# A change to a kernel

A Trainium2 kernel in raw Bass. Each change is traced through the code before it is run; then its result is given, and at the end why.

## The inputs

From the reference program:

~~~python
kernel_name = 'mk_gnn_resnorm_d4_gnn_r32_d251a2'
~~~

The reference program's inputs, by name, type and shape:

~~~text
x: float32 [3125, 128]
src: int32 [103125]
dst: int32 [103125]
edge_attr_13: float32 [103125, 13]
edge_type_64: int32 [103125]
edge_weight1: float32 [103125, 1]
L0_gnn_W: float32 [128, 128]
L0_gnn_att_src: float32 [4, 32]
L0_gnn_att_dst: float32 [4, 32]
L0_gnn_W_edge: float32 [13, 128]
L0_gnn_att_edge: float32 [4, 32]
L0_gnn_bias: float32 [128]
L0_gnn_ln_gamma: float32 [128]
L0_gnn_ln_beta: float32 [128]
L1_gnn_weight: float32 [8, 128, 128]
L1_gnn_w_comp: float32 [64, 8]
L1_gnn_h_bias: float32 [128]
L1_gnn_loop_weight: float32 [128, 128]
L2_gnn_Wq1: float32 [128, 128]
L2_gnn_bq1: float32 [128]
L2_gnn_Wk1: float32 [128, 128]
L2_gnn_bk1: float32 [128]
L2_gnn_Wv1: float32 [128, 128]
L2_gnn_bv1: float32 [128]
L2_gnn_Ws1: float32 [128, 128]
L2_gnn_bs1: float32 [128]
L2_gnn_Wq2: float32 [128, 128]
L2_gnn_bq2: float32 [128]
L2_gnn_Wk2: float32 [128, 128]
L2_gnn_bk2: float32 [128]
L2_gnn_Wv2: float32 [128, 128]
L2_gnn_bv2: float32 [128]
L2_gnn_Ws2: float32 [128, 128]
L2_gnn_bs2: float32 [128]
L3_gnn_W1: float32 [128, 128]
L3_gnn_b1: float32 [128]
L3_gnn_W2: float32 [128, 128]
L3_gnn_b2: float32 [128]
~~~

## The kernel

This version passes the check below. Parts that the changes do not touch are left out, as marked.

~~~python
from contextlib import ExitStack
import concourse.bass as bass
from concourse import mybir
ALU = mybir.AluOpType
ACT = mybir.ActivationFunctionType
AX = mybir.AxisListType
F32 = mybir.dt.float32
I32 = mybir.dt.int32
F16 = mybir.dt.float16
N = 3125
E = 103125
D = 128
BN = 121
NB = 26
NP = NB * BN
T = 33
CH = 128 * T
MORE = E // CH
SMAX = NB + MORE + 2
BIG = 1.0e30
BATCH = [list(range(g, min(g + 4, T))) for g in range(0, T, 4)]
NG = len(BATCH)
EPS = 1e-5
SLOTS = 64
PAIRS = (BN + 1) // 2
CB = 9
BANKS = -(-PAIRS // CB)
HI = 4
HBANKS = -(-NB // HI)
NT = -(-E // 128)
# ... lines 31 to 37 stand in the diff
    def clear():
        nc.clear_and_free_semaphores(own)
        nc.all_engine_barrier()
    ctx.callback(clear)
    def sem(n):
        own.append(nc.alloc_semaphore(name=name + n))
        return own[-1]
    return sem
def layernorm(nc, dve, act_sem, dve_sem, y, mean, var, tmp, count):
    inv = 1.0 / D
    nc.vector.tensor_reduce(mean[:], y[:], AX.X, ALU.add)
    dve.drain()
    nc.vector.tensor_scalar(mean[:], mean[:], inv, None, ALU.mult)
    dve.drain()
    nc.vector.tensor_tensor(y[:], y[:], mean[:].unsqueeze(2).broadcast_to([BN, NB, D]), ALU.subtract)
    dve.drain()
    nc.vector.tensor_tensor(tmp[:], y[:], y[:], ALU.mult)
    dve.drain()
    nc.vector.tensor_reduce(var[:], tmp[:], AX.X, ALU.add)
    dve.drain()
    nc.vector.tensor_scalar(var[:], var[:], inv, EPS, ALU.mult, ALU.add).then_inc(dve_sem, 1)
    dve.wait_ge(act_sem, count)
    nc.vector.reciprocal(var[:], var[:])
    dve.drain()
    nc.vector.tensor_tensor(y[:], y[:], var[:].unsqueeze(2).broadcast_to([BN, NB, D]), ALU.mult)
    dve.drain()
def build(nc, a, out):
    with ExitStack() as top:
        def keep(name, shape, dt=F32):
            return top.enter_context(nc.sbuf_tensor(name, shape, dt))
        X = keep("X", [BN, NB, D])
        RES = keep("RES", [BN, NB, 152])
        Q = keep("Q", [BN, NB, D])
        SKIP = keep("SKIP", [BN, NB, D])
        eye = keep("eye", [128, 128])
        iota = keep("iota", [128, 128])
        pidx = keep("pidx", [128, 1])
        base_t = keep("base_t", [128, SMAX])
        off_t = keep("off_t", [128, SMAX])
        neg_t = keep("neg_t", [128, SMAX])
        keep_t = keep("keep_t", [128, SMAX])
        steps_i = keep("steps_i", [1, 2 * SMAX + 2], I32)
        cnt1 = keep("cnt1", [BN, NB])
        deg = keep("deg", [BN, NB])
        more_i = keep("more_i", [1, 1], I32)
        wide_i = keep("wide_i", [1, 1], I32)
# ... lines 84 to 110 left out
        with ExitStack() as ctx:
            g["dense"] = (ctx.enter_context(nc.sbuf_tensor("kT", [D, NP], F32)),
                          ctx.enter_context(nc.sbuf_tensor("qT", [D, NP], F32)),
                          ctx.enter_context(nc.sbuf_tensor("VAL", [BN, NB, D + 1], F32)))
# ... lines 115 to 121 left out
def plan_steps(nc, a, X, eye, iota, pidx, base_t, off_t, neg_t, keep_t, steps_i):
    PF = E // 128 + 1
    with ExitStack() as ctx:
        sb = lambda n, s, dt=F32: ctx.enter_context(nc.sbuf_tensor(n, s, dt))
        sem = phase_semaphores(nc, ctx, "plan")
        dsti = sb("dsti", [128, PF], I32)
# ... lines 128 to 140 left out
        ps = ctx.enter_context(nc.psum_tensor("ps_plan", [128, 512], F32))
        ps2 = ctx.enter_context(nc.psum_tensor("ps_plan2", [128, 512], F32))
        loaded, counted, summed, ready, spread = (sem(n) for n in ("loaded", "counted", "summed", "ready", "spread"))
# ... lines 144 to 153 left out
        def _(dve):
# ... lines 155 to 163 left out
            dve.wait_ge(summed, 1)
# ... lines 165 to 168 left out
            nc.vector.tensor_tensor(big1[:], cnt[:].unsqueeze(2).broadcast_to([1, NB, MORE]),
                                    ch[:].unsqueeze(1).broadcast_to([1, NB, MORE]), ALU.is_gt)
# ... lines 171 to 177 left out
            nc.vector.tensor_tensor(past[:], endn[:].unsqueeze(1).broadcast_to([1, SMAX, NB]),
                                    iota[0:1, 0:SMAX].unsqueeze(2).broadcast_to([1, SMAX, NB]), ALU.is_le)
            dve.drain()
            nc.vector.tensor_reduce(row[:, 0, :], past[:], AX.X, ALU.add)
            for k, v in ((1, cnt), (2, nst)):
                nc.vector.tensor_tensor(prod[:], past[:], v[:].unsqueeze(1).broadcast_to([1, SMAX, NB]), ALU.mult)
# ... lines 184 to 221 left out
        def _(pe):
            pe.wait_ge(counted, 1)
            nc.tensor.matmul(ps[0:1, 0:NB + 1], ones[:, 0:1], part[:], start=True, stop=True).then_inc(summed, 1)
            pe.wait_ge(ready, 1)
            nc.tensor.matmul(ps2[:, 0:3 * SMAX], ones[0:1, :], row[:, 3:6, :], start=True, stop=True).then_inc(spread, 1)
def project(g, name, weights, table, kind, scale=1.0, source=None):
# ... lines 228 to 230 left out
    width = table.shape[1]
    with ExitStack() as ctx:
        sb = lambda n, s, dt=F32: ctx.enter_context(nc.sbuf_tensor(name + n, s, dt))
        sem = phase_semaphores(nc, ctx, name)
        if kind == "copy":
            stored = sem("stored")
            block = ctx.enter_context(nc.Block())
            @block.sync
            def _(sp):
                sp.dma_start(table.rearrange("(b p) f -> p b f", p=BN), source[:, :, 0:D]).then_inc(stored, 16)
# ... lines 241 to 248 left out
        psT = ctx.enter_context(nc.psum_tensor(name + "psT", [128, 2, 512], F32))
        psY = ctx.enter_context(nc.psum_tensor(name + "psY", [128, 2, 512], F32))
        loaded, turned, copied, made, used, stored, rooted = (
            sem(n) for n in ("loaded", "turned", "copied", "made", "used", "stored", "rooted"))
# ... lines 253 to 255 left out
        def _(sp):
            for i, (wn, bn) in enumerate(weights):
# ... lines 258 to 260 left out
            if kind == "gat":
                for i, n in enumerate(("L0_gnn_att_src", "L0_gnn_att_dst")):
# ... lines 263 to 266 left out
            sp.dma_start(table.rearrange("(b p) f -> p b f", p=BN), rows[:]).then_inc(stored, 16)
            sp.wait_ge(stored, 16)
        @block.tensor
        def _(pe):
            pe.wait_ge(loaded, 16 * n_loads)
            for b in range(NB + 1):
# ... lines 273 to 276 left out
                if b >= 1:
# ... lines 278 to 281 left out
                    nc.tensor.matmul(psY[0:BN, c % 2, 0:W], xT[:, c % 2, :], w[:], start=True, stop=True).then_inc(made, 1)
        @block.scalar
        def _(act):
            for b in range(NB):
                act.wait_ge(turned, b + 1)
                if b >= 2:
                    act.wait_ge(made, b - 1)
                nc.scalar.copy(xT[:, b % 2, :], psT[:, b % 2, 0:BN]).then_inc(copied, 1)
        @block.vector
        def _(dve):
            dve.wait_ge(loaded, 16 * n_loads)
            for b in range(NB):
                dve.wait_ge(made, b + 1)
# ... lines 295 to 305 left out
            if kind == "gat":
                h = rows[:, :, 4:4 + D]
                for i in range(2):
                    nc.vector.tensor_tensor(tmp[:], h, att[:, i:i + 1, :].broadcast_to([BN, NB, D]), ALU.mult)
# ... lines 310 to 319 left out
def load_edges(sp, a, buf, what, e, loaded):
    if what == "dst_p":
        w = a[what][bass.ds(e, CH + 2)]
# ... lines 323 to 332 left out
def load_steps(sp, g, a, buffers, loaded, done):
# ... lines 334 to 338 left out
    with sp.Fori(1, g["n_steps"](sp)) as s:
        for sem, each in done:
            sp.wait_ge(sem, s * each)
        issue(s)
def attention_pass(g, name, table, width, H, gat):
    nc, a, RES, Q = (g[k] for k in ("nc", "a", "RES", "Q"))
    C = D // H
# ... lines 346 to 348 left out
    GW = fo + 1 + extra
    NC = D + 2 * H + 1 + extra
    QW = 4 if gat else D
    with ExitStack() as ctx:
        sb = lambda n, s, dt=F32: ctx.enter_context(nc.sbuf_tensor(name + n, s, dt))
        sem = phase_semaphores(nc, ctx, name)
        G = sb("G", [128, 2, T, GW])
# ... lines 356 to 359 left out
        OT = sb("OT", [BN, CH])
        O = sb("O", [128, T, BN])
# ... lines 362 to 371 left out
        TI = sb("TI", [128, 6, H])
        TS = sb("TS", [H, 6, 128])
        UV = sb("UV", [H, 2, 128])
        LR = sb("LR", [H, 2, 128])
# ... lines 376 to 386 left out
        psQ = ctx.enter_context(nc.psum_tensor(name + "psQ", [128, 3, 512], F32))
        psA = ctx.enter_context(nc.psum_tensor(name + "psA", [128, 512], F32))
        psT = ctx.enter_context(nc.psum_tensor(name + "psT", [128, 2, 512], F32))
        psB = ctx.enter_context(nc.psum_tensor(name + "psB", [128, 512], F32))
        names = ("waited", "rows_wanted", "scores_made", "edges_in", "edges_used", "slots_free", "spread_ready", "spread_free", "targets_ready", "ends_ready",
                 "ends_turned", "carry_ready", "carry_turned", "diff_ready", "weights_done", "values_ready",
                 "sums_done", "sums_free", "merge_ready", "merge_done", "pe_waited", "consts", "squared", "one_set")
        S = {n: sem(n) for n in names}
        gathered = [[sem(f"gathered{u}{b}") for b in range(NG)] for u in range(2)]
        sources_in = [sem(f"sources_in{u}") for u in range(2)]
# ... lines 397 to 399 left out
        def _(sp):
            if gat:
                sp.dma_start(wed[:].rearrange("p a f -> p (a f)"), a["L0_gnn_W_edge"].rearrange("a f -> (a f)").partition_broadcast(128)).then_inc(S["consts"], 16)
                sp.dma_start(atte[:], a["L0_gnn_att_edge"].rearrange("h c -> (h c)").partition_broadcast(128)).then_inc(S["consts"], 16)
# ... lines 404 to 409 left out
            with sp.Fori(0, g["n_pairs"](sp)) as i:
                for u in range(2):
# ... lines 412 to 415 left out
                    sp.sem_inc(S["waited"], 1)
# ... lines 417 to 419 left out
                    sp.sem_inc(S["waited"], 1)
# ... lines 421 to 423 left out
        def _(pool):
            with pool.Fori(0, g["n_pairs"](pool)) as i:
                for u in range(2):
                    pool.wait_ge(sources_in[u], i * 16 + 16)
                    for b, tiles in enumerate(BATCH):
                        pool.wait_ge(S["slots_free"], (i * 2 + u) * NG + (b + 1))
                        pool.sem_inc(S["rows_wanted"], 1)
                        for t in tiles:
                            nc.gpsimd.indirect_dma_start(
                                out=G[:, u, t, 0:width], out_offset=None, in_=table,
                                in_offset=bass.IndirectOffsetOnAxis(ap=src[:, u, t:t + 1], axis=0)).then_inc(gathered[u][b], 16)
        @block.tensor
        def _(pe):
            pe.sem_inc(S["slots_free"], 2 * NG)
            with pe.Fori(0, g["n_pairs"](pe)) as i:
                for u in range(2):
# ... lines 440 to 442 left out
                    onehot = OT[:].rearrange("d (p t) -> d t p", t=T)
                    if gat:
                        pe.wait_ge(S["spread_free"], s + 1)
                        for t in range(T):
                            mmi = nc.tensor.matmul(psQ[:, u, t * QW:(t + 1) * QW], onehot[:, t, :],
                                                   Q[:, bass.ds(blk, 1), 0:QW].rearrange("p a f -> p (a f)"), start=True, stop=True)
                        mmi.then_inc(S["spread_ready"], 1)
                    for b, tiles in enumerate(BATCH if not gat else ()):
                        pe.wait_ge(S["spread_free"], s * NG + b + 1)
                        for j, t in enumerate(tiles):
                            mmi = nc.tensor.matmul(psQ[:, b % 3, j * QW:(j + 1) * QW], onehot[:, t, :],
# ... lines 454 to 456 left out
                    for k in range(6):
                        mmi = nc.tensor.transpose(psT[0:H, k // 4, (k % 4) * 128:(k % 4 + 1) * 128], TI[:, k, :], g["eye"][:])
# ... lines 459 to 461 left out
                    for k in range(2):
                        mmi = nc.tensor.transpose(psB[:, k * H:(k + 1) * H], LR[:, k, :], g["eye"][0:H, 0:H])
                    mmi.then_inc(S["carry_turned"], 1)
                    pe.wait_ge(S["sums_free"], s + 1)
                    for b, tiles in enumerate(BATCH):
                        pe.wait_ge(S["values_ready"], s * NG + b + 1)
                        for t in tiles:
                            mmi = nc.tensor.matmul(psA[0:BN, 0:NC], O[:, t, :], G[:, u, t, vo:vo + NC],
# ... lines 470 to 474 left out
                    pe.sem_inc(S["slots_free"], 1)
# ... lines 476 to 494 left out
        def _(dve):
# ... lines 496 to 540 left out
            with dve.Fori(0, g["n_pairs"](dve)) as i:
                for u in range(2):
# ... lines 543 to 545 left out
                    for b, tiles in enumerate(BATCH):
                        n = len(tiles)
                        t0, t1 = tiles[0], tiles[-1] + 1
# ... lines 549 to 598 left out
                    for b, tiles in enumerate(BATCH):
                        t0, t1 = tiles[0], tiles[-1] + 1
                        v = G[:, u, t0:t1, vo:vo + D].rearrange("p t (h c) -> p t h c", h=H)
                        V.tensor_tensor(v, v, bc(G[:, u, t0:t1, wo:wo + H].unsqueeze(3), [128, t1 - t0, H, C]), ALU.mult).then_inc(S["values_ready"], 1)
                    prepare(s + 1, 1 - u)
                    for b, tiles in enumerate(BATCH):
                        dve.wait_ge(S["slots_free"], s * NG + (2 * NG + b + 1))
# ... lines 606 to 616 left out
                    V.tensor_tensor(mm[:, 0:2 * H].rearrange("p (k h) -> p k h", k=2), mm[:, 0:2 * H].rearrange("p (k h) -> p k h", k=2),
                                    bc(ST[:, D + H:D + 2 * H].unsqueeze(1), [BN, 2, H]), ALU.subtract).then_inc(S["merge_ready"], 1)
# ... lines 619 to 631 left out
def count_neighbours(g):
# ... lines 633 to 637 left out
    with ExitStack() as ctx:
        sb = lambda n, s, dt=F32: ctx.enter_context(nc.sbuf_tensor("cn" + n, s, dt))
        sem = phase_semaphores(nc, ctx, "cn")
# ... lines 641 to 655 left out
        L = sb("L", [128, 2, PAIRS, BN], F16)
        K = sb("K", [128, 2, PAIRS, 2 * NB], F16)
        CO = sb("CO", [BN, 2, NB, BN])
        ps = ctx.enter_context(nc.psum_tensor("cnps", [128, BANKS, 512], F32))
        psT = ctx.enter_context(nc.psum_tensor("cnpsT", [128, 512], F32))
        S = {n: sem(n) for n in ("ready", "totalled", "summed", "started", "paired", "starts_known", "tabled", "turned", "turned_out",
                                 "places_ready", "blocks_ready", "counted", "copied", "waited")}
        stored = [sem(f"stored{u}") for u in range(2)]
        fetched = [sem(f"fetched{k}") for k in range(len(groups))]
        block = ctx.enter_context(nc.Block())
        @block.gpsimd
        def _(pool):
            pool.wait_ge(S["starts_known"], 1)
            src_flat = a["src_p"].rearrange("(e a) -> e a", a=1)
            for k, blocks in enumerate(groups):
                for b in blocks:
                    for h in range(2):
                        nc.gpsimd.indirect_dma_start(
                            out=raw[:, b, h, :], out_offset=None, in_=src_flat,
                            in_offset=bass.IndirectOffsetOnAxis(ap=startp[:, b, h:h + 1], axis=0)).then_inc(fetched[k], 16)
        @block.vector
        def _(dve):
# ... lines 678 to 698 left out
            V.tensor_tensor(cum[:, 2, :], cum[:, 1, :], cum[:, 0, :], ALU.subtract).then_inc(S["summed"], 1)
# ... lines 700 to 710 left out
            for k, blocks in enumerate(groups):
# ... lines 712 to 714 left out
                V.tensor_tensor(v, iota[0:PAIRS, 0:SLOTS].unsqueeze(1).unsqueeze(1).broadcast_to(shape),
                                degp[:, b0:b0 + n, :].unsqueeze(3).broadcast_to(shape), ALU.is_lt)
# ... lines 717 to 731 left out
            dve.sem_inc(S["counted"], 2 * BANKS)
            dve.sem_inc(S["copied"], BANKS)
            for u in range(2):
                dve.sem_inc(stored[u], 16)
            dve.wait_ge(S["turned_out"], len(groups))
            with dve.Fori(0, NB // 2) as i:
                for u in range(2):
                    dve.wait_ge(S["counted"], (i * 2 + u) * BANKS + BANKS)
                    for c, pairs in enumerate(chunks):
                        p0, n = pairs[0], len(pairs)
                        lb, hb = (LH[:, bass.ds(i * 2 + u, 1), k, p0:p0 + n].rearrange("p a n -> p (a n)") for k in range(2))
                        V.tensor_tensor(K[:, u, p0:p0 + n, :], ioh[:].unsqueeze(1).broadcast_to([128, n, 2 * NB]),
                                        hb.unsqueeze(2).broadcast_to([128, n, 2 * NB]), ALU.is_equal).then_inc(S["blocks_ready"], 1)
                        V.tensor_tensor(L[:, u, p0:p0 + n, :], iol[:].unsqueeze(1).broadcast_to([128, n, BN]),
                                        lb.unsqueeze(2).broadcast_to([128, n, BN]), ALU.is_equal).then_inc(S["places_ready"], 1)
        @block.tensor
        def _(pe):
# ... lines 749 to 751 left out
            pe.wait_ge(S["summed"], 1)
# ... lines 753 to 755 left out
            for h in range(2):
# ... lines 757 to 759 left out
                mmi = nc.tensor.matmul(psT[0:n, h * 64 + NB:h * 64 + 2 * NB], pick, deg[:], start=True, stop=True)
            mmi.then_inc(S["paired"], 1)
            for k, blocks in enumerate(groups):
# ... lines 763 to 765 left out
                for i, b in enumerate(blocks):
                    for h, x in enumerate((lo, hi)):
                        mmi = nc.tensor.transpose(psT[:, (2 * i + h) * PAIRS:(2 * i + h + 1) * PAIRS],
                                                  x[:, b].rearrange("p a j -> p (a j)"), eye[0:PAIRS, 0:PAIRS])
                mmi.then_inc(S["turned"], 1)
            with pe.Fori(0, NB // 2) as i:
                for u in range(2):
                    for c, pairs in enumerate(chunks):
# ... lines 774 to 777 left out
                        for j, p in enumerate(pairs):
                            mmi = nc.tensor.matmul(ps[0:BN, c, j * 2 * NB:(j + 1) * 2 * NB], L[:, u, p, :], K[:, u, p, :],
                                                   start=True, stop=True)
                        mmi.then_inc(S["counted"], 1)
        @block.scalar
        def _(act):
            for k, blocks in enumerate(groups):
# ... lines 785 to 788 left out
            with act.Fori(0, NB // 2) as i:
                for u in range(2):
                    act.wait_ge(stored[u], i * 16 + 16)
                    for c, pairs in enumerate(chunks):
# ... lines 793 to 798 left out
        def _(sp):
            with sp.Fori(0, NB // 2) as i:
                for u in range(2):
                    sp.wait_ge(S["copied"], (i * 2 + u) * BANKS + 2 * BANKS)
                    sp.sem_inc(S["waited"], 1)
                    sp.dma_start(counts[bass.ds(i * 2 + u, 1)].rearrange("a l n -> (a l) n"),
# ... lines 805 to 807 left out
def count_neighbours_any(g):
    nc, a, counts, iota = (g[k] for k in ("nc", "a", "counts", "iota"))
    banks = [list(range(h, min(h + HI, NB))) for h in range(0, NB, HI)]
    with ExitStack() as ctx:
        sb = lambda n, s, dt=F32: ctx.enter_context(nc.sbuf_tensor("ca" + n, s, dt))
        sem = phase_semaphores(nc, ctx, "ca")
        src = sb("src", [128, T], I32)
        dst = sb("dst", [128, T], I32)
# ... lines 816 to 820 left out
        L = sb("L", [128, BN], F16)
        K = sb("K", [128, NP], F16)
        acc = sb("acc", [BN, NP])
        ps = ctx.enter_context(nc.psum_tensor("caps", [128, HBANKS, 512], F32))
        S = {n: sem(n) for n in ("keys_in", "waited", "edges_in", "hot", "counted", "added", "stored")}
# ... lines 826 to 829 left out
        def _(sp):
            sp.dma_start(keys[:], a["keys"].partition_broadcast(128)).then_inc(S["keys_in"], 16)
            sp.sem_inc(S["added"], 1)
            n = steps(sp)
            with sp.If(n > 0), sp.Fori(0, n) as s:
                e = sp.value_load(g["steps_i"][0:1, bass.ds(s + SMAX, 1)], min_val=0, max_val=E)
                blk = sp.value_load(g["steps_i"][0:1, bass.ds(s, 1)], min_val=0, max_val=NB - 1)
                sp.wait_ge(S["added"], s + 1)
                sp.sem_inc(S["waited"], 1)
                sp.dma_start(src[:], a["src_p"][bass.ds(e, CH)].rearrange("(p t) -> p t", p=128)).then_inc(S["edges_in"], 16)
                sp.dma_start(dst[:], a["dst_p"][bass.ds(e + 1, CH)].rearrange("(p t) -> p t", p=128)).then_inc(S["edges_in"], 16)
                sp.wait_ge(S["added"], s + 2)
                sp.sem_inc(S["waited"], 1)
                sp.dma_start(counts[bass.ds(blk, 1)].rearrange("a l n -> (a l) n"), acc[:]).then_inc(S["stored"], 16)
                sp.wait_ge(S["stored"], s * 16 + 16)
                sp.sem_inc(S["edges_in"], 1)
        @block.vector
        def _(dve):
# ... lines 848 to 853 left out
            with dve.If(n > 0), dve.Fori(0, n) as s:
                sc = bass.ds(s, 1)
# ... lines 856 to 881 left out
                for k, his in enumerate(banks):
                    c = slice(his[0] * BN, (his[-1] + 1) * BN)
# ... lines 884 to 886 left out
                V.memset(out_of[:], 0.0).then_inc(S["added"], 1)
        @block.tensor
        def _(pe):
            n = steps(pe)
            with pe.If(n > 0), pe.Fori(0, n) as s:
                for t in range(T):
                    pe.wait_ge(S["hot"], s * T + t + 1)
                    for k, his in enumerate(banks):
                        mmi = nc.tensor.matmul(ps[0:BN, k, 0:len(his) * BN], L[:], K[:, his[0] * BN:(his[-1] + 1) * BN],
                                               start=(t == 0), stop=(t == T - 1))
                    mmi.then_inc(S["counted"], 1)
def dense_sum(g, name):
    nc, RES, SKIP, counts = (g[k] for k in ("nc", "RES", "SKIP", "counts"))
    with ExitStack() as ctx:
        sem = phase_semaphores(nc, ctx, name)
        C = ctx.enter_context(nc.sbuf_tensor(name + "C", [BN, 2, NB, BN], F32))
        ps = ctx.enter_context(nc.psum_tensor(name + "ps", [128, 2, 512], F32))
        S = {n: sem(n) for n in ("waited", "summed", "taken")}
        counts_in = [sem(f"counts_in{u}") for u in range(2)]
        block = ctx.enter_context(nc.Block())
        @block.sync
        def _(sp):
            with sp.Fori(0, NB // 2) as i:
                for u in range(2):
                    sp.wait_ge(S["summed"], i * 2 + u + 1)
                    sp.sem_inc(S["waited"], 1)
                    sp.dma_start(C[:, u].rearrange("p h d -> p (h d)"),
                                 counts[bass.ds(i * 2 + u, 1)].rearrange("a l n -> (a l) n")).then_inc(counts_in[u], 16)
        @block.tensor
        def _(pe):
            pe.sem_inc(S["summed"], 2)
            with pe.Fori(0, NB // 2) as i:
                for u in range(2):
                    pe.wait_ge(counts_in[u], i * 16 + 16)
                    pe.wait_ge(S["taken"], i * 2 + u + 1)
                    for h in range(NB):
                        mmi = nc.tensor.matmul(ps[0:BN, u, 0:D], C[:, u, h, :], SKIP[:, h, :], start=(h == 0), stop=(h == NB - 1))
                    mmi.then_inc(S["summed"], 1)
        @block.vector
        def _(dve):
            dve.sem_inc(S["taken"], 2)
            with dve.Fori(0, NB // 2) as i:
                for u in range(2):
                    dve.wait_ge(S["summed"], i * 2 + u + 3)
                    nc.vector.tensor_copy(RES[:, bass.ds(i * 2 + u, 1), 0:D].rearrange("p a f -> p (a f)"),
                                          ps[0:BN, u, 0:D]).then_inc(S["taken"], 1)
            dve.drain()
def tile_tables(g):
    nc, a, eye, wide_i = (g[k] for k in ("nc", "a", "eye", "wide_i"))
    with ExitStack() as ctx:
        sb = lambda n, s, dt=F32: ctx.enter_context(nc.sbuf_tensor("tt" + n, s, dt))
        sem = phase_semaphores(nc, ctx, "tt")
        dst = sb("dst", [128, NT], I32)
        first = sb("first", [128, NT], I32)
        w = sb("w", [128, NT])
        real = sb("real", [128, NT])
        top = sb("top", [128, 1])
        one = sb("one", [1, 1])
        ps = ctx.enter_context(nc.psum_tensor("ttps", [128, 512], F32))
        loaded, reduced, turned = (sem(n) for n in ("loaded", "reduced", "turned"))
        block = ctx.enter_context(nc.Block())
        @block.sync
        def _(sp):
            sp.dma_start(dst[:], a["dst_cols"]).then_inc(loaded, 16)
            sp.dma_start(first[:], a["dst_cols"][0, :].partition_broadcast(128)).then_inc(loaded, 16)
        @block.vector
        def _(dve):
            V = nc.vector
            dve.wait_ge(loaded, 32)
            node_in_window(nc, w, dst, first)
            dve.drain()
            V.tensor_scalar(real[:], w[:], float(2 * NP), None, ALU.is_lt)
            dve.drain()
            V.tensor_tensor(w[:], w[:], real[:], ALU.mult)
            dve.drain()
            V.tensor_reduce(top[:], w[:], AX.X, ALU.max).then_inc(reduced, 1)
            dve.wait_ge(turned, 1)
            V.tensor_reduce(one[:], ps[0:1, 0:128], AX.X, ALU.max)
            dve.drain()
            V.tensor_scalar(wide_i[:], one[:], float(WIN), None, ALU.is_ge)
            dve.drain()
        @block.tensor
        def _(pe):
            pe.wait_ge(reduced, 1)
            nc.tensor.matmul(ps[0:1, 0:128], top[:], eye[:], start=True, stop=True).then_inc(turned, 1)
def node_in_window(nc, w, dst, first):
    v = lambda x: x[:, 0:NT].rearrange("p (g t) -> p g t", t=GT)
    for tiles in TB:
        t0, n = tiles[0], len(tiles)
        nc.vector.tensor_tensor(v(w)[:, :, t0:t0 + n], v(dst)[:, :, t0:t0 + n],
                                v(first)[:, :, t0:t0 + 1].broadcast_to([128, NT // GT, n]), ALU.subtract)
def relation_tiles(g, name, table):
    nc, a, RES, X, iota, eye = (g[k] for k in ("nc", "a", "RES", "X", "iota", "eye"))
    NBAS = 8
    NGR = NT // GT
    with ExitStack() as ctx:
# ... lines 983 to 989 stand in the diff
        wgt = sb("wgt", [128, NT + GT])
# ... lines 991 to 997 stand in the diff
        bases = sb("bases", [D, NBAS, D])
# ... lines 999 to 1016 stand in the diff
                sp.dma_start(dst_, src_).then_inc(S["consts"], 16)
            sp.dma_start(typ[:, 0, :], a["type_p"][0:GT * 128].partition_broadcast(64)).then_inc(types_in[0], 16)
# ... lines 1019 to 1052 stand in the diff
                        k = (i * 2 + u) * NBT + (b + 1)
                        pe.wait_ge(S["products_ready"], k)
                        pe.wait_ge(gathered[u][b], i * (16 * len(tiles)) + 16 * len(tiles))
                        pe.wait_ge(S["added"], k)
                        p = (u * NBT + b) % 2
                        for j, t in enumerate(tiles):
# ... lines 1059 to 1070 stand in the diff
                        pe.wait_ge(S["x_copied"], b - 1)
                    nc.tensor.transpose(psX[:, b % 2, 0:BN], X[:, b, :], eye[0:BN, 0:BN]).then_inc(S["x_turned"], 1)
                if b == 0:
                    pe.wait_ge(S["added"], NGR * NBT + 2)
                if b >= 1:
                    c = b - 1
                    pe.wait_ge(S["x_copied"], c + 1)
                    if c >= 2:
                        pe.wait_ge(S["rows_used"], c - 1)
                    for k in range(NBAS):
                        nc.tensor.matmul(psR[0:BN, c % 2, 0:D], AT[:, c * BN:(c + 1) * BN, k], bases[:, k, :], start=(k == 0), stop=False)
                    nc.tensor.matmul(psR[0:BN, c % 2, 0:D], xT[:, c % 2, :], loopw[:], start=False, stop=True).then_inc(S["rows_done"], 1)
        @block.scalar
        def _(act):
            for b in range(NB):
                act.wait_ge(S["x_turned"], b + 1)
                if b >= 2:
                    act.wait_ge(S["rows_done"], b - 1)
                nc.scalar.copy(xT[:, b % 2, :], psX[:, b % 2, 0:BN]).then_inc(S["x_copied"], 1)
        @block.vector
        def _(dve):
            V = nc.vector
            dve.sem_inc(S["types_ready"], 1)
            dve.wait_ge(S["consts"], 96)
            node_in_window(nc, w, dst, first)
            V.memset(w[:, NT:], 0.0)
            V.memset(wgt[:, NT:], 0.0)
            def match_types(u):
                V.tensor_scalar(tyo[:], typ[:, u, :], g["iota_p"][0:64, 0:1], None, ALU.is_equal).then_inc(S["types_ready"], 1)
# ... lines 1100 to 1121 stand in the diff
                for u in range(2):
                    later = bass.ds((i * 2 + u + 1) * GT, GT)
                    dve.wait_ge(types_in[1 - u], i * 16 + (16 + 16 * u))
                    match_types(1 - u)
                    match_targets(1 - u, later)
                    for b, tiles in enumerate(TB):
                        k = (i * 2 + u) * NBT + b
                        p = (u * NBT + b) % 2
# ... lines 1130 to 1143 stand in the diff
                V.tensor_copy(RES[:, b, 0:D], psR[0:BN, b % 2, 0:D]).then_inc(S["rows_used"], 1)
            dve.drain()
def relation_pass(g, name, table):
    nc, a, RES, X = (g[k] for k in ("nc", "a", "RES", "X"))
    NBAS = 8
    HB = NBAS // 2
    with ExitStack() as ctx:
        sb = lambda n, s, dt=F32: ctx.enter_context(nc.sbuf_tensor(name + n, s, dt))
        sem = phase_semaphores(nc, ctx, name)
        G = sb("G", [128, T, D])
        src = sb("src", [128, T], I32)
        dst3 = sb("dst3", [128, T + 2], I32)
        wgt = sb("wgt", [128, T])
        typ = sb("typ", [64, CH], I32)
        tyo = sb("tyo", [64, CH])
        wc = sb("wc", [64, NBAS])
        coef = sb("coef", [128, T, NBAS])
        dstf = sb("dstf", [128, T + 2])
        O = sb("O", [128, T, BN])
        CO = sb("CO", [128, 4, NBAS, BN])
        ST = sb("ST", [D, NBAS, BN])
        bases = sb("bases", [D, NBAS, D])
        loopw = sb("loopw", [D, D])
        XB = sb("XB", [BN, D])
        xT = sb("xT", [D, BN])
        psA = ctx.enter_context(nc.psum_tensor(name + "psA", [128, 2, 512], F32))
        psC = ctx.enter_context(nc.psum_tensor(name + "psC", [128, 512], F32))
        psX = ctx.enter_context(nc.psum_tensor(name + "psX", [128, 512], F32))
        psR = ctx.enter_context(nc.psum_tensor(name + "psR", [128, 512], F32))
        S = {n: sem(n) for n in ("consts", "waited", "edges_in", "edges_used", "slots_free", "types_ready", "coef_made", "products_ready",
                                 "products_used", "sums_done", "sums_free", "block_ready", "block_turned", "block_copied", "rows_done",
                                 "rows_used")}
        gathered = [sem(f"gathered{b}") for b in range(NG)]
        block = ctx.enter_context(nc.Block())
        @block.sync
        def _(sp):
            sp.dma_start(wc[:], a["L1_gnn_w_comp"]).then_inc(S["consts"], 16)
            sp.dma_start(bases[:], a["L1_gnn_weight"].rearrange("b i o -> i b o")).then_inc(S["consts"], 16)
            sp.dma_start(loopw[:], a["L1_gnn_loop_weight"]).then_inc(S["consts"], 16)
            with sp.If(g["is_wide"](sp) > 0):
                load_steps(sp, g, a, [(src, "src_p"), (dst3, "dst_p"), (typ, "type_p"), (wgt, "weight_p")], S["edges_in"],
                           [(gathered[-1], 16 * len(BATCH[-1])), (S["edges_used"], 1)])
        @block.gpsimd
        def _(pool):
            with pool.If(g["is_wide"](pool) > 0), pool.Fori(0, g["n_steps"](pool)) as s:
                pool.wait_ge(S["edges_in"], s * 64 + 64)
                for b, tiles in enumerate(BATCH):
                    pool.wait_ge(S["slots_free"], s * NG + b + 1)
                    pool.sem_inc(S["waited"], 1)
                    for t in tiles:
                        nc.gpsimd.indirect_dma_start(
                            out=G[:, t, :], out_offset=None, in_=table,
                            in_offset=bass.IndirectOffsetOnAxis(ap=src[:, t:t + 1], axis=0)).then_inc(gathered[b], 16)
        @block.tensor
        def _(pe):
            pe.sem_inc(S["slots_free"], NG)
            pe.wait_ge(S["consts"], 48)
            with pe.If(g["is_wide"](pe) > 0), pe.Fori(0, g["n_steps"](pe)) as s:
                pe.wait_ge(S["types_ready"], s + 1)
                onehot = tyo[:].rearrange("r (p t) -> r t p", t=T)
                for t in range(T):
                    mmi = nc.tensor.matmul(psC[:, t * NBAS:(t + 1) * NBAS], onehot[:, t, :], wc[:], start=True, stop=True)
                mmi.then_inc(S["coef_made"], 1)
# ... lines 1207 to 1209 left out
                for b, tiles in enumerate(BATCH):
                    pe.wait_ge(gathered[b], s * (16 * len(tiles)) + 16 * len(tiles))
                    for t in tiles:
                        pe.wait_ge(S["products_ready"], s * T + t + 1)
                        for k in range(2):
                            mmi = nc.tensor.matmul(psA[:, k, 0:HB * BN], G[:, t, :],
                                                   CO[:, t % 4, k * HB:(k + 1) * HB, :].rearrange("p b d -> p (b d)"),
                                                   start=(t == 0), stop=(t == T - 1))
                        mmi.then_inc(S["products_used"], 1)
                    pe.wait_ge(S["products_used"], s * T + tiles[-1] + 1)
                    pe.sem_inc(S["slots_free"], 1)
                mmi = nc.tensor.matmul(psR[0:1, 0:1], wc[0:1, 0:1], wc[0:1, 0:1], start=True, stop=True)
                mmi.then_inc(S["sums_done"], 1)
                pe.wait_ge(S["block_copied"], s + 1)
                pe.wait_ge(S["rows_used"], s * 2 + 2)
                for k in range(NBAS):
                    nc.tensor.matmul(psR[0:BN, 0:D], ST[:, k, :], bases[:, k, :], start=(k == 0), stop=False)
                nc.tensor.matmul(psR[0:BN, 0:D], xT[:], loopw[:], start=False, stop=True).then_inc(S["rows_done"], 1)
        @block.vector
        def _(dve):
# ... lines 1230 to 1232 left out
            dve.sem_inc(S["sums_free"], 1)
            dve.sem_inc(S["rows_used"], 1)
            with dve.If(g["is_wide"](dve) > 0), dve.Fori(0, g["n_steps"](dve)) as s:
                blk = dve.value_load(g["steps_i"][0:1, bass.ds(s, 1)], min_val=0, max_val=NB - 1)
                sc = bass.ds(s, 1)
                dve.wait_ge(S["edges_in"], s * 64 + 64)
                V.tensor_scalar(tyo[:], typ[:], g["iota_p"][0:64, 0:1], None, ALU.is_equal).then_inc(S["types_ready"], 1)
                V.tensor_copy(XB[:], X[:, bass.ds(blk, 1), :].rearrange("p a f -> p (a f)")).then_inc(S["block_ready"], 1)
                V.tensor_scalar(dstf[:], dst3[:], g["base_t"][:, sc], None, ALU.subtract)
                dve.drain()
                V.tensor_tensor(O[:], g["iota"][:, 0:BN].unsqueeze(1).broadcast_to([128, T, BN]),
                                dstf[:, 1:T + 1].unsqueeze(2).broadcast_to([128, T, BN]), ALU.is_equal)
                dve.wait_ge(S["coef_made"], s + 1)
                V.tensor_tensor(coef[:], psC[:, 0:T * NBAS].rearrange("p (t b) -> p t b", b=NBAS),
                                wgt[:].unsqueeze(2).broadcast_to([128, T, NBAS]), ALU.mult).then_inc(S["edges_used"], 1)
                dve.drain()
                for t in range(T):
                    if t >= 4:
                        dve.wait_ge(S["products_used"], s * T + t - 3)
                    V.tensor_tensor(CO[:, t % 4], O[:, t:t + 1, :].broadcast_to([128, NBAS, BN]),
                                    coef[:, t, :].unsqueeze(2).broadcast_to([128, NBAS, BN]), ALU.mult).then_inc(S["products_ready"], 1)
# ... lines 1254 to 1262 left out
                dve.sem_inc(S["sums_free"], 1)
                dve.sem_inc(S["rows_used"], 1)
                dve.wait_ge(S["rows_done"], s + 1)
                V.tensor_copy(RES[:, bass.ds(blk, 1), 0:D].rearrange("p a f -> p (a f)"), psR[0:BN, 0:D]).then_inc(S["rows_used"], 1)
                dve.drain()
def project_turned(g, name, c, source):
    nc, a, Q, SKIP, eye, dense = (g[k] for k in ("nc", "a", "Q", "SKIP", "eye", "dense"))
    kT, qT, VAL = dense
    with ExitStack() as ctx:
        sb = lambda n, s, dt=F32: ctx.enter_context(nc.sbuf_tensor(name + n, s, dt))
        sem = phase_semaphores(nc, ctx, name)
# ... lines 1274 to 1277 left out
        psX = ctx.enter_context(nc.psum_tensor(name + "psX", [128, 2, 512], F32))
        psY = ctx.enter_context(nc.psum_tensor(name + "psY", [128, 2, 512], F32))
        psZ = ctx.enter_context(nc.psum_tensor(name + "psZ", [128, 2, 512], F32))
        loaded, turned, copied, made, used = (sem(n) for n in ("loaded", "turned", "copied", "made", "used"))
        block = ctx.enter_context(nc.Block())
        @block.sync
        def _(sp):
            for i, n in enumerate("kqvs"):
# ... lines 1286 to 1292 left out
        def _(pe):
            pe.wait_ge(loaded, 128)
            for b in range(NB + 1):
# ... lines 1296 to 1299 left out
                if b >= 1:
# ... lines 1301 to 1306 left out
                    for i in range(2):
                        mmi = nc.tensor.matmul(psZ[:, u, i * BN:(i + 1) * BN], w[:, i, :], xT[:, u, :], start=True, stop=True)
                    mmi.then_inc(made, 1)
        @block.scalar
        def _(act):
            for b in range(NB):
                act.wait_ge(turned, b + 1)
                if b >= 2:
                    act.wait_ge(made, b - 1)
                nc.scalar.copy(xT[:, b % 2, :], psX[:, b % 2, 0:BN]).then_inc(copied, 1)
        @block.vector
        def _(dve):
# ... lines 1319 to 1321 left out
            for b in range(NB):
                u = b % 2
                at = slice(b * BN, (b + 1) * BN)
                dve.wait_ge(made, b + 1)
# ... lines 1326 to 1331 left out
def dense_attention(g, name):
# ... lines 1333 to 1337 left out
    with ExitStack() as ctx:
        sb = lambda n, s, dt=F32: ctx.enter_context(nc.sbuf_tensor(name + n, s, dt))
        sem = phase_semaphores(nc, ctx, name)
        C = sb("C", [BN, 2, NB, BN])
        Z = sb("Z", [BN, 2, NB, BN])
# ... lines 1343 to 1347 left out
        psS = ctx.enter_context(nc.psum_tensor(name + "psS", [128, HBANKS, 512], F32))
        psM = ctx.enter_context(nc.psum_tensor(name + "psM", [128, 512], F32))
        turned_top, spread_top, sums = psM[0:BN, 0:BN], psM[0:BN, BN:2 * BN], psM[0:BN, 2 * BN:2 * BN + D + 1]
        S = {n: sem(n) for n in ("consts", "waited", "masked", "scored", "scores_taken", "maxed", "max_turned", "diag_ready",
                                 "spread", "shifted", "exped", "weighted", "summed", "sums_taken")}
        counts_in = [sem(f"counts_in{u}") for u in range(2)]
        block = ctx.enter_context(nc.Block())
        def over_blocks(eng, body):
            body(0, 0, True, False)
            with eng.Fori(0, NB // 2 - 1) as i:
# ... lines 1358 to 1361 left out
        def _(sp):
            for u in range(2):
                sp.dma_start(C[:, u].rearrange("p h d -> p (h d)"), counts[u]).then_inc(counts_in[u], 16)
            with sp.Fori(0, NB // 2 - 1) as i:
                for u in range(2):
                    sp.wait_ge(S["weighted"], (i * 2 + u) * NQ + NQ)
                    sp.sem_inc(S["waited"], 1)
                    sp.dma_start(C[:, u].rearrange("p h d -> p (h d)"),
                                 counts[bass.ds(i * 2 + u + 2, 1)].rearrange("a l n -> (a l) n")).then_inc(counts_in[u], 16)
        @block.tensor
        def _(pe):
            def sum_values(b, u):
                for q, (h0, h1) in enumerate(parts):
                    pe.wait_ge(S["weighted"], b * NQ + (q + 1))
                    for h in range(h0, h1):
                        mmi = nc.tensor.matmul(sums, Z[:, u, h, :], VAL[:, h, :], start=(h == 0), stop=(h == NB - 1))
                mmi.then_inc(S["summed"], 1)
            def body(b, u, first, last):
                for c, his in enumerate(banks):
                    if not first:
                        pe.wait_ge(S["scores_taken"], (b - 1) * HBANKS + (c + 1))
                    for j, h in enumerate(his):
                        at = qT[:, b * BN:(b + 1) * BN] if first or last else qT[:, bass.ds(b * BN, BN)]
                        mmi = nc.tensor.matmul(psS[0:BN, c, j * BN:(j + 1) * BN], kT[:, h * BN:(h + 1) * BN], at, start=True, stop=True)
                    mmi.then_inc(S["scored"], 1)
# ... lines 1387 to 1394 left out
            pe.wait_ge(S["consts"], 1)
# ... lines 1396 to 1399 left out
        def _(act):
            def mask(u):
                nc.scalar.activation(Z[:, u], C[:, u], ACT.Relu, bias=big[:], scale=-BIG).then_inc(S["masked"], 1)
            def body(b, u, first, last):
                if not last:
                    if not first:
                        act.wait_ge(S["summed"], b)
                    act.wait_ge(counts_in[1 - u], b * 8 + 16 if not u else b * 8 + 24)
                    mask(1 - u)
                for q, (h0, h1) in enumerate(parts):
                    act.wait_ge(S["shifted"], b * NQ + (q + 1))
                    nc.scalar.activation(Z[:, u, h0:h1, :], Z[:, u, h0:h1, :], ACT.Exp).then_inc(S["exped"], 1)
            act.wait_ge(S["consts"], 1)
# ... lines 1413 to 1416 left out
        def _(pool):
            def body(b, u, first, last):
                for q, (h0, h1) in enumerate(parts):
# ... lines 1420 to 1423 left out
        def _(dve):
            V = nc.vector
            def take_sums(b, at):
                dve.wait_ge(S["summed"], b + 1)
                V.tensor_copy(at, sums).then_inc(S["sums_taken"], 1)
            def body(b, u, first, last):
# ... lines 1430 to 1445 left out
                for h0, h1 in parts:
                    V.tensor_tensor(Z[:, u, h0:h1, :], Z[:, u, h0:h1, :],
                                    spread_top.unsqueeze(1).broadcast_to([BN, h1 - h0, BN]), ALU.subtract).then_inc(S["shifted"], 1)
# ... lines 1449 to 1451 left out
            dve.sem_inc(S["consts"], 1)
# ... lines 1453 to 1455 left out
def finish_parts(g, name, work, loads=(), n_sqrt=0, store=None, exps=None):
    nc, a = g["nc"], g["a"]
    with ExitStack() as ctx:
        sb = lambda n, s, dt=F32: ctx.enter_context(nc.sbuf_tensor(name + n, s, dt))
        sem = phase_semaphores(nc, ctx, name)
# ... lines 1461 to 1465 left out
        loaded, asked, rooted, stored = (sem(n) for n in ("loaded", "asked", "rooted", "stored"))
# ... lines 1467 to 1496 left out
def gat_finish(g):
    nc, X, RES, Q, SKIP, cnt1 = (g[k] for k in ("nc", "X", "RES", "Q", "SKIP", "cnt1"))
    H, C = 4, 32
# ... lines 1500 to 1517 left out
        V.scalar_tensor_tensor(out=al, in0=al, scalar=0.2, in1=al, op0=ALU.mult, op1=ALU.max)
# ... lines 1519 to 1556 left out
        V.scalar_tensor_tensor(out=X[:], in0=y, scalar=0.0, in1=X[:], op0=ALU.max, op1=ALU.add)
# ... lines 1558 to 1569 left out
        V.scalar_tensor_tensor(out=X[:], in0=y, scalar=0.0, in1=X[:], op0=ALU.max, op1=ALU.add)
# ... lines 1571 to 1573 left out
def transformer_finish(g, name, H, last):
    nc, X, RES, SKIP = (g[k] for k in ("nc", "X", "RES", "SKIP"))
    C = D // H
# ... lines 1577 to 1649 left out
~~~

## The check

Each version is built for the chip and then run in the instruction-level simulator with its race detector on. The run must end, and the outputs must be finite and agree with the reference within bounds. A version can fail by a data race, a semaphore race, a deadlock, NaN or inf, wrong values, a read of memory that it has not written, or a refusal by the build. The simulator fills memory that was never written with NaN and refuses most reads of bytes that still belong to an earlier tile.

## Change 1, to the kernel above

~~~diff
--- before.py
+++ after.py
@@ -31,7 +31,7 @@
 GT = 13
 TB = [list(range(0, 5)), list(range(5, 9)), list(range(9, 13))]
 TBMAX = max(len(b) for b in TB)
-WIN = 32
+WIN = 24
 ROUND = 1.5 * 2 ** 23
 def phase_semaphores(nc, ctx, name):
     own = []
@@ -983,7 +983,7 @@
         sb = lambda n, s, dt=F32: ctx.enter_context(nc.sbuf_tensor(name + n, s, dt))
         sem = phase_semaphores(nc, ctx, name)
         G = sb("G", [128, 2, GT, D])
-        idx = sb("idx", [128, 2, GT], I32)
+        idx = sb("idx", [128, NT], I32)
         dst = sb("dst", [128, NT], I32)
         first = sb("first", [128, NT], I32)
         w = sb("w", [128, NT + GT])
@@ -991,7 +991,6 @@
         typ = g["Q"][0:64].bitcast(I32).rearrange("p b f -> p (b f)")[:, 0:2 * GT * 128].rearrange("p (u e) -> p u e", u=2)
         tyo = g["SKIP"][0:64].rearrange("p b f -> p (b f)")[:, 0:GT * 128]
         wc = sb("wc", [64, NBAS])
-        coef = sb("coef", [128, 2, GT, NBAS])
         OW = sb("OW", [128, 2, GT, WIN])
         CO = sb("CO", [128, 2, TBMAX, WIN, NBAS])
         AT = sb("AT", [128, NP + WIN, NBAS])
@@ -999,18 +998,17 @@
         loopw = sb("loopw", [D, D])
         xT = sb("xT", [D, 2, BN])
         psW = ctx.enter_context(nc.psum_tensor(name + "psW", [128, 2, 512], F32))
-        psC = ctx.enter_context(nc.psum_tensor(name + "psC", [128, 512], F32))
+        psC = ctx.enter_context(nc.psum_tensor(name + "psC", [128, 2, 512], F32))
         psX = ctx.enter_context(nc.psum_tensor(name + "psX", [128, 2, 512], F32))
         psR = ctx.enter_context(nc.psum_tensor(name + "psR", [128, 2, 512], F32))
-        S = {n: sem(n) for n in ("consts", "waited", "types_ready", "coef_made", "coef_used", "products_ready", "summed",
-                                 "slots_free", "added", "x_turned", "x_copied", "rows_done", "rows_used")}
-        sources_in = [sem(f"sources_in{u}") for u in range(2)]
+        S = {n: sem(n) for n in ("consts", "idx_in", "waited", "types_ready", "coef_made", "products_ready", "summed", "added", "x_turned", "x_copied", "rows_done", "rows_used")}
         types_in = [sem(f"types_in{u}") for u in range(2)]
         gathered = [[sem(f"gathered{u}{b}") for b in range(len(TB))] for u in range(2)]
         NBT = len(TB)
         block = ctx.enter_context(nc.Block())
         @block.sync
         def _(sp):
+            sp.dma_start(idx[:], a["src_cols"]).then_inc(S["idx_in"], 16)
             for dst_, src_ in ((dst[:], a["dst_cols"]), (first[:], a["dst_cols"][0, :].partition_broadcast(128)),
                                (wgt[:, 0:NT], a["weight_cols"]), (wc[:], a["L1_gnn_w_comp"]),
                                (bases[:], a["L1_gnn_weight"].rearrange("b i o -> i b o")), (loopw[:], a["L1_gnn_loop_weight"])):
@@ -1019,34 +1017,32 @@
             with sp.Fori(0, NGR // 2) as i:
                 for u in range(2):
                     sp.wait_ge(S["types_ready"], i * 2 + u + 1)
-                    sp.wait_ge(S["slots_free"], (i * 2 + u) * NBT + NBT)
                     sp.sem_inc(S["waited"], 1)
-                    sp.dma_start(idx[:, u, :], a["src_cols"][:, bass.ds((i * 2 + u) * GT, GT)]).then_inc(sources_in[u], 16)
                     sp.dma_start(typ[:, 1 - u, :], a["type_p"][bass.ds((i * 2 + u + 1) * (GT * 128), GT * 128)].partition_broadcast(64)
                                  ).then_inc(types_in[1 - u], 16)
         @block.gpsimd
         def _(pool):
-            with pool.Fori(0, NGR // 2) as i:
-                for u in range(2):
-                    pool.wait_ge(sources_in[u], i * 16 + 16)
-                    for b, tiles in enumerate(TB):
-                        pool.wait_ge(S["slots_free"], (i * 2 + u) * NBT + (b + 1))
-                        pool.sem_inc(S["waited"], 1)
-                        for t in tiles:
-                            nc.gpsimd.indirect_dma_start(
-                                out=G[:, u, t, :], out_offset=None, in_=table,
-                                in_offset=bass.IndirectOffsetOnAxis(ap=idx[:, u, t:t + 1], axis=0)).then_inc(gathered[u][b], 16)
+            pool.wait_ge(S["idx_in"], 16)
+            for q in range(NGR):
+                for b, tiles in enumerate(TB):
+                    k = q * NBT + b
+                    if q >= 2:
+                        pool.wait_ge(S["summed"], k - 2 * NBT + 1)
+                    for t in tiles:
+                        nc.gpsimd.indirect_dma_start(
+                            out=G[:, q % 2, t, :], out_offset=None, in_=table,
+                            in_offset=bass.IndirectOffsetOnAxis(ap=idx[:, q * GT + t:q * GT + t + 1], axis=0)
+                        ).then_inc(gathered[q % 2][b], 16)
         @block.tensor
         def _(pe):
-            pe.sem_inc(S["slots_free"], 2 * NBT)
             pe.wait_ge(S["consts"], 96)
             onehot = tyo[:].rearrange("r (t p) -> r t p", p=128)
-            def coefficients():
+            def coefficients(v):
                 for t in range(GT):
-                    mmi = nc.tensor.matmul(psC[:, t * NBAS:(t + 1) * NBAS], onehot[:, t, :], wc[:], start=True, stop=True)
+                    mmi = nc.tensor.matmul(psC[:, v, t * NBAS:(t + 1) * NBAS], onehot[:, t, :], wc[:], start=True, stop=True)
                 mmi.then_inc(S["coef_made"], 1)
             pe.wait_ge(S["types_ready"], 2)
-            coefficients()
+            coefficients(0)
             with pe.Fori(0, NGR // 2) as i:
                 for u in range(2):
                     for b, tiles in enumerate(TB):
@@ -1059,12 +1055,9 @@
                             mmi = nc.tensor.matmul(psW[:, p, 0:WIN * NBAS], G[:, u, t, :],
                                                    CO[:, p, j].rearrange("p w b -> p (w b)"), start=(j == 0), stop=(t == tiles[-1]))
                         mmi.then_inc(S["summed"], 1)
-                        pe.wait_ge(S["summed"], k)
-                        pe.sem_inc(S["slots_free"], 1)
                         if b == 0:
                             pe.wait_ge(S["types_ready"], (i * 2 + u) + 3)
-                            pe.wait_ge(S["coef_used"], (i * 2 + u) + 1)
-                            coefficients()
+                            coefficients(1 - u)
             for b in range(NB + 1):
                 if b < NB:
                     if b >= 2:
@@ -1100,22 +1093,20 @@
             def match_targets(u, gt):
                 V.tensor_tensor(OW[:, u], iota[:, 0:WIN].unsqueeze(1).broadcast_to([128, GT, WIN]),
                                 w[:, gt].unsqueeze(2).broadcast_to([128, GT, WIN]), ALU.is_equal)
-            def weigh(u, gt):
-                V.tensor_tensor(coef[:, u], psC[:, 0:GT * NBAS].rearrange("p (t b) -> p t b", b=NBAS),
-                                wgt[:, gt].unsqueeze(2).broadcast_to([128, GT, NBAS]), ALU.mult).then_inc(S["coef_used"], 1)
+                dve.drain()
+                V.tensor_tensor(OW[:, u], OW[:, u], wgt[:, gt].unsqueeze(2).broadcast_to([128, GT, WIN]), ALU.mult)
             def products(u, b, p):
                 t0, n = TB[b][0], len(TB[b])
+                made = psC[:, u, t0 * NBAS:(t0 + n) * NBAS].rearrange("p (t b) -> p t b", b=NBAS)
                 V.tensor_tensor(CO[:, p, 0:n], OW[:, u, t0:t0 + n, :].unsqueeze(3).broadcast_to([128, n, WIN, NBAS]),
-                                coef[:, u, t0:t0 + n, :].unsqueeze(2).broadcast_to([128, n, WIN, NBAS]),
-                                ALU.mult).then_inc(S["products_ready"], 1)
+                                made.unsqueeze(2).broadcast_to([128, n, WIN, NBAS]), ALU.mult).then_inc(S["products_ready"], 1)
             dve.wait_ge(types_in[0], 16)
             match_types(0)
             dve.drain()
             match_targets(0, slice(0, GT))
             V.memset(AT[:], 0.0)
+            dve.drain()
             dve.wait_ge(S["coef_made"], 1)
-            weigh(0, slice(0, GT))
-            dve.drain()
             products(0, 0, 0)
             dve.sem_inc(S["added"], 2)
             with dve.Fori(0, NGR // 2) as i:
@@ -1130,14 +1121,12 @@
                         if b + 1 < NBT:
                             products(u, b + 1, 1 - p)
                         else:
+                            dve.wait_ge(S["coef_made"], i * 2 + u + 2)
                             products(1 - u, 0, 1 - p)
                         base = dve.value_load(first[0:1, bass.ds((i * 2 + u) * GT + tiles[0], 1)], min_val=0, max_val=N - 1)
                         at = AT[:, bass.ds(base, WIN), :].rearrange("p w b -> p (w b)")
                         dve.wait_ge(S["summed"], k + 1)
                         V.tensor_tensor(at, at, psW[:, p, 0:WIN * NBAS], ALU.add).then_inc(S["added"], 1)
-                        if b == 0:
-                            dve.wait_ge(S["coef_made"], i * 2 + u + 2)
-                            weigh(1 - u, later)
                         dve.drain()
             for b in range(NB):
                 dve.wait_ge(S["rows_done"], b + 1)
~~~

### Trace

1. Hunks in order.
 - `WIN` goes from 32 to 24. It touches `OW`, `CO`, `AT`, psW columns, and the wide test in `tile_tables`.
 - `idx` becomes `[128, NT]`.
 - `coef` goes.
 - psC gains a second bank.
 - Semaphores `slots_free`, `coef_used` and `sources_in` go, and `idx_in` comes.
 - SP loads all of `src_cols` once and drops its `slots_free` wait and per-group load.
 - Pool is unrolled over 62 groups and waits on `summed`.
 - PE: `coefficients(v)` picks a bank, and the `slots_free` and `coef_used` lines go.
 - DVE: the weight moves into `OW`, `products` reads psC, a drain moves, and the `coef_made` wait moves to the last batch.

2. Sizes. NT = ceil(103125/128) = 806, GT = 13, NGR = 62, NBT = 3, so 186 batches. SBUF per partition: `idx` 104 to 3224 B (+3120), `coef` −832, `OW` −832, `CO` −2560, `AT` −256. The net is −1360 B, so the phase shrinks.

3. PSUM. psW 2, psC 2, psX 2, psR 2 make 8 banks. Does anything persistent hold a bank? `count_neighbours` opens `cnps` with BANKS = ceil(61/9) = 7 plus `cnpsT`, also 8, under the same outer build. Eight fit. psC uses 13·8 = 104 columns per bank and psW 24·8 = 192, both under 512.

4. `WIN` = 24. Could a batch span more than 24 nodes and lose edges? The average is 33 edges per node, so 640 edges cover about 20 nodes. If some window reaches 24, `V.tensor_scalar(wide_i[:], one[:], float(WIN), None, ALU.is_ge)` raises the flag with the same constant, and `relation_pass` rewrites RES. `AT` has NP+24 rows, and the largest base 3124 plus 24 is 3148, below 3170. Both arms give right rows.

5. `idx`. Written once by `sp.dma_start(idx[:], a["src_cols"]).then_inc(S["idx_in"], 16)`. Pool waits for 16, the full count, before any read; the Trainium skill's DMA page says only the full 16 means landed. Columns q·13+t run from 0 to 805, all written. The old slices reached column 793+13 = 806, so the source has those columns; its full declared shape is on lines left out.

6. Pool's reuse of G. Slot (q%2, tiles of b) was last read by batch k−6. Pool waits `summed` ≥ k−5. First wait, q=2, b=0: k=6, value 1, reached when batch 0 finishes. Middle, q=31, b=1: k=94, value 89, batch 88 done. Last: k=185, value 180, batch 179 done. `summed` rides on the last matmul of a batch; the skill's tensor engine page says matmuls complete in program order, so every read of that batch is finished. This replaces the PE's own wait and `slots_free` increment.

7. `gathered`. PE waits (i+1)·16·len. Can a later round's increments meet an earlier wait? The next round on the same (u, b) is issued only after `summed` for the earlier batch, which follows PE's wait. Only one round is ever in flight, and each wait needs its whole sum. Last: 31·80 = 2480 for b=0, and 31 rounds are issued. Closed.

8. SP without `slots_free`. Does the load into `typ[:, 1 - u]` lose its guard? At q=2 it waits `types_ready` ≥ 3. The counts are 1 (sem_inc), 2 (`match_types(0)`), 3 (`match_types(1)` in trip 0), so the reader of typ[1] is done. At q=1 it waits 2, the reader of typ[0]. The removed wait protected `idx` only. `types_in[0]` ends at 16+31·16 = 512, and DVE's last wait is 30·16+32 = 512.

9. `tyo` overwrite. `match_types` in trip q+1 must follow the PE reads of trip q. The moved wait `dve.wait_ge(S["coef_made"], i * 2 + u + 2)` sits at b=2 of trip q, still before trip q+1. Before trip 0, `coef_made` ≥ 1 is waited. The last wait asks 63; PE makes 1+62 = 63.

10. psC overwrite with `coef_used` gone. In trip q PE writes bank 1−u after batch 3q's matmuls. The former readers of that bank are the products of group q−1, batches 3q−3 to 3q−1. PE at b=0 has waited `products_ready` ≥ 3q+1, which is the product of batch 3q, issued on DVE after those readers. Trip 1 writes bank 0: it waits 4, so batches 0, 1, 2 have been read. Meanwhile DVE reads bank u for batches 3q+1 and 3q+2: a different bank, so no collision. The product of 3q+3 reads bank 1−u only after `coef_made` ≥ q+2. Ordered both ways.

11. Deadlock question. DVE at b=2 of trip q waits `coef_made` q+2; PE issues that after batch 3q and `types_ready` ≥ q+3. DVE raises `types_ready` to q+3 at the start of trip q. Batch 3q needs `added` ≥ 3q+1: 2 plus 3q−1 adds, all from before. Batch 3q's gather needs `summed` 3q−5. SP needs `types_ready` q+1. No cycle.

12. `OW` and the weight. `is_equal`, `dve.drain()`, then an in-place multiply over identical addresses. The weight columns `wgt[:, 0:NT]` come under consts 96, and the tail 806..818 is memset and drained after `match_types(0)`. In the loop, `OW[:, 1-u]` is read at b=2, after the drains ending b=0 and b=1. In the prologue, the drain after `V.memset(AT[:], 0.0)` covers both the multiply and AT. The former readers of `OW[:, 1-u]` lie before drains in trip q−1.

13. Operands. `products` has one PSUM input and one SBUF input, which the skill's PSUM page allows (at most one tensor input from PSUM), with the same free-dimension count as before. The view columns t0·8 to (t0+n)·8 lie inside the written 104. The arithmetic is (one-hot·weight)·coefficient, equal to the old product since one-hot is 0 or 1.

14. `CO` reuse. Batch m+1 writes CO[1−p]; its reader, batch m−1, was awaited through `summed` ≥ m in DVE's previous batch step. Extra batch 186 writes CO[0], read last by batch 184, awaited at 185. The removed names appear nowhere in the remaining printed lines of `relation_tiles`.

15. Forecast. No fault was found. The riskiest new access is PE's write of the psC bank against `products` reading it; PE's `products_ready` ≥ 3q+1 wait and DVE's moved `coef_made` wait close it. What remains is the unseen shape of `src_cols`. A pass is expected.

Verdict before the run: it passes the check (chance of passing: 88 in 100).

### Result

The version passed the check. It also gave the right result on a Trainium2 chip.

## Why change 1 passed

A near version failed with a data race:

~~~text
RaceCondition: Single-core race (core 0)
READ(t1OW) without proper synchronization with prior op WRITE(t1OW) which is DVE instruction #2515, but this READ is only synchronized with DVE instructions through #2514.
Prior Instruction I-6967 : DVE TensorTensor out=[dt.float32@t1OW_set:[[624, 128], [1, 312]]] in=[dt.float32@t1OW_set:[[624, 128], [1, 312]], dt.float32@t1wgt_set:[[819, 128], [1, 13], [0, 24]]] op=AluOpType.mult 
[cut]
~~~

From that version to this one:

~~~diff
--- before.py
+++ after.py
@@ -1106,4 +1106,5 @@
             match_targets(0, slice(0, GT))
             V.memset(AT[:], 0.0)
+            dve.drain()
             dve.wait_ge(S["coef_made"], 1)
             products(0, 0, 0)
~~~

The weak place is the prologue. `match_targets(0, slice(0, GT))` now ends with the in-place multiply of `OW[:, u]` by `wgt`, and `products(0, 0, 0)` reads that tile on the same engine soon after. The added `dve.drain()` after `V.memset(AT[:], 0.0)` stands between them.

The other candidate, `dve.wait_ge(S["coef_made"], 1)`, cannot serve. PE makes that count from `types_ready`, which `match_types(0)` raises before the multiply is issued.

The near version lacks only that drain. Its message names the multiply writing t1OW, DVE #2515, as the prior write, and a read covered only through #2514. The read is likely `products(0, 0, 0)`, and #2514 likely the `is_equal`, which the drain inside `match_targets` covers.

In the kernel before the change the in-place multiply of `OW` does not exist. There the `is_equal` write of `OW` was covered by the drain after `weigh(0, slice(0, GT))`, a line this change removes.

The deciding rule, that issue order on DVE does not order a read after a write, comes from the message. The Trainium skill's VectorE page agrees, but adds that one intervening DVE op removed the stale read; the memset is such an op, so harm from the near version on a chip is unclear (not run). Inside the loop, the drains ending b=0 and b=1 precede the read of `OW[:, 1-u]`.

The trace in hindsight. The forecast was right. Step 12 decided it: "the drain after `V.memset(AT[:], 0.0)` covers both the multiply and AT" names the very line whose absence made the near version race. Recounted: SBUF net −1360 B; 2+2+2+2 = 8 banks; last gather wait 180; `gathered` total 2480 for b=0; `types_in[0]` total 512; `coef_made` total 63.

Step 15 ranked the psC bank as the riskiest access. That access is ordered by `products_ready` at 3q+1 and the moved `coef_made` wait, but the near run shows that the `OW` prologue was the tighter spot.

Step 5 rested on the unprinted shape of `src_cols`; the pass settles that doubt. The build accepting the 8 banks and the right values settle steps 3 and 4 for these inputs.

To carry over. When an edit adds a write to a tile on one engine and removes the step whose drain covered that tile, check that a drain or a wait depending on the new write stands before the next read, in the prologue as well as in the loop. A wait on another engine's count covers the write only if that count depends on it.
